# A change to a kernel

A Trainium2 kernel in raw Bass. Each change is traced through the code before it is run; then its result is given, and at the end why.

## The kernel

This version passes the check below. Parts that the changes do not touch are left out, as marked.

~~~python
import concourse.bass as bass
from concourse import mybir
from contextlib import ExitStack
B, D, H, HD = 4, 256, 16, 16
P = 128
G = D // P
TB = 128
CH = 32
NC = TB // CH
N = B * TB
KC = 4
HIST = KC - 1
# ... lines 13 to 33 left out
        bank = banks[turn % len(banks)]
# ... lines 35 to 39 left out
        bank, use = self.place[name, i]
# ... lines 41 to 43 left out
        bank, use = self.place[name, i]
# ... lines 45 to 51 left out
    def wait(self, engine, back=0):
# ... lines 53 to 61 left out
def stages(j, NB):
    on = {s: j + ahead for s, ahead in (("A", 2), ("B", 1), ("C", 0), ("P", -1)) if 0 <= j + ahead < NB}
# ... lines 64 to 66 left out
def network_kernel(nc, x, wproj, wo, wdelta, wb_state, wgate, wc_state, wshared, wexp, wquant, sel,
                   ident, heads, mean, drow, brow, gbrow, convw, onorm, alog, bdelta, lower, out):
    T = x.shape[1]
    NB = T // TB
    HALVES = 2
    FIRST = NB * 11 // 16
    NR = 4
    CAP = B * FIRST * TB + TILE
    NTH = [B * TB * blocks * TOPK // TILE + E - 1 for blocks in (FIRST, NB - FIRST)]
# ... lines 76 to 81 left out
    with ExitStack() as ctx:
# ... lines 83 to 89 left out
        identity = sb("identity", [P, P])
# ... lines 91 to 117 left out
        zeros = sb("zeros", [P, 2 * D])
# ... lines 119 to 157 left out
        before = sb1("before", [P, P])
# ... lines 159 to 165 left out
        stats, mv, std, off = ({ph: sb1(f"{name}_{ph}", [P, NC] + tail) for ph in ("pre", "route")}
# ... lines 167 to 185 left out
        SL = (NTH[1] + LAG - 30) // (FIRST - 2)
# ... lines 187 to 214 left out
        for ph in ("tail", "quant"):
            for room, name, tail in ((stats, "stats", [6]), (mv, "mv", [2]), (std, "std", []), (off, "off", [])):
                room[ph] = sb(f"{name}_{ph}", [P, NC] + tail)
        ps = ctx.enter_context(nc.psum_tensor("ps", [P, 8, 512], F32))
        ST, AP, RU, QP = 3, 4, 6, 7
# ... lines 220 to 227 left out
        s_var, s_ln, s_std, s_off, s_xn = ({ph: sem(f"{name}_{ph}") for ph in PHASES}
                                           for name in ("s_var", "s_ln", "s_std", "s_off", "s_xn"))
        s_init = sem("s_init")
        s_aneg = sem("s_aneg")
        s_later = sem("s_later")
        s_skip = sem("s_skip")
        s_ready = sem("s_ready")
        s_wqr = sem("s_wqr")
        s_hist = sem("s_hist")
        s_conv = sem("s_conv")
        s_silu = sem("s_silu")
        s_sq = sem("s_sq")
        s_n2s = sem("s_n2s")
        s_nln = sem("s_nln")
        s_norm = sem("s_norm")
        s_kn = sem("s_kn")
        s_prod = sem("s_prod")
        s_kne = sem("s_kne")
        s_ap = sem("s_ap")
        s_apf = sem("s_apf")
        s_tt = sem("s_tt")
        s_r = sem("s_r")
        s_qs = sem("s_qs")
        s_kt = sem("s_kt")
        s_bv = sem("s_bv")
        s_oT = sem("s_oT")
        s_rev = sem("s_rev")
        s_tr = sem("s_tr")
        s_uev = sem("s_uev")
        s_ku = sem("s_ku")
        s_pu = sem("s_pu")
        s_sev = sem("s_sev")
        s_oev = sem("s_oev")
        s_osq = sem("s_osq")
        s_ored = sem("s_ored")
        s_oln = sem("s_oln")
        s_orn = sem("s_orn")
        s_on = sem("s_on")
        s_took = sem("s_took")
        s_idx = sem("s_idx")
        s_idx_y = sem("s_idx_y")
        s_x1 = sem("s_x1")
        s_scat = sem("s_scat")
        s_dA, s_dB, s_dP, s_dT = (sem(f"s_d{n}") for n in "ABPT")
        s_tabf = sem("s_tabf")
        s_tab = sem("s_tab")
        s_ztab = sem("s_ztab")
        s_zero = sem("s_zero")
        s_ends = [sem(f"s_ends{h}") for h in range(HALVES)]
        s_xt = [sem(f"s_xt{n}") for n in range(NX)]
        s_wr = [sem(f"s_wr{n}") for n in range(NW)]
        s_2s = sem("s_2s")
        s_ys = [sem(f"s_ys{n}") for n in range(NY)]
        s_x3 = [sem(f"s_x3{n}") for n in range(NX3)]
        s_yg = [sem(f"s_yg{n}") for n in range(4)]
        s_comb = sem("s_comb")
        s_spi = sem("s_spi")
        s_sp = sem("s_sp")
        s_da = sem("s_da")
        s_hs = sem("s_hs")
        s_store = sem("s_store")
        s_d3, s_dq = sem("s_d3"), sem("s_dq")
        constants = ((identity[:], ident), (a_log[:], alog),
                     (o_norm[:], onorm), (w_proj[:], wproj), (conv_w[:], convw), (ones_head[:], heads),
                     (w_o[:], wo), (w_gate[:], wgate), (gbias_row[:], gbrow), (lower_tri[:], lower),
                     (w_shared[:], wshared), (bias_row[:, 0:D], brow[0:1, :]),
                     (bias_row[:, D:2 * D], brow[0:1, :]),
                     (ones_mean[:], mean), (b_delta[:], bdelta))
        later = ((qa0.rearrange("p (o d) -> p o d", d=D), wquant), (w_delta[:], wdelta), (w_bs[:], wb_state), (d_diag[:].rearrange("p k d -> p (k d)"), drow))
        later += tuple((w_cs[32 * b:32 * b + 32, :], wc_state[32 * b:32 * b + 32, b * D:(b + 1) * D])
                           for b in range(B))
        ALL_CONST = 16 * len(constants)
        ALL_LATER = 16 * len(later)
        CHUNKS = NC * NB
        SENT = 16 * NC * TOPK
        block = ctx.enter_context(nc.Block())
        def quad(b):
            return slice(32 * b, 32 * b + 32)
        def by_quadrant(dram, sbuf):
            for b in range(B):
                yield dram[b].rearrange("(c t) d -> t c d", t=CH), sbuf[quad(b)]
        @block.tensor
# ... lines 310 to 316 stand in the diff
                    pe.wait_ge(s_xe[bank], use)
                return bank
            def done(last, bank):
                last.then_inc(s_xf[bank], 1)
            banks = (0, 1, 2)
            def turn_rows(name, i, src, *gs):
                for g in gs or range(G):
                    bank = into(f"{name}{g}", i)
                    for c in range(NC):
                        last = pe.transpose(ps[:, bank, c * P:(c + 1) * P], src[:, c, g * P:(g + 1) * P],
                                            identity[:])
                    done(last, bank)
            def pairs(i, c):
                pe.wait_ge(s_kne, 2 * (i + 1))
                pe.wait_ge(s_prod, i + 1)
                pe.wait_ge(s_apf, NC * i + c)
                for b in range(B):
                    for e in range(2):
                        for g in range(G):
                            at = slice(b * TB + c * CH, b * TB + (c + 1) * CH)
                            for q in range(4):
                                last = pe.matmul(ps[quad(q), AP + g, b * 128 + e * 64:b * 128 + e * 64 + 64],
                                                 kne[quad(q), e, g, at], nq[quad(q), i % 2, :, g, at],
                                                 start=True, stop=True)
                last.then_inc(s_ap, 1)
            def from_state(j, c):
                n = NC * j + c
                pe.wait_ge(s_prod, j + 1)
                pe.wait_ge(s_sev, n + 1)
                if n:
                    pe.wait_ge(s_uev, n)
                    pe.wait_ge(s_oev, n)
                for kind, bank in ((0, RU), (1, QP)):
                    for g in range(G):
                        for b in range(B):
                            for q in range(4):
                                last = pe.matmul(ps[quad(q), bank, 32 * (4 * g + b):32 * (4 * g + b) + 32],
                                                 nq[quad(q), j % 2, kind, g, b * TB + c * CH:b * TB + (c + 1) * CH],
                                                 s_sb[quad(q), g, b, :], start=kind == 0 or (g == 0 and b == 0),
                                                 stop=kind == 0, skip_group_check=kind == 1)
                    if kind == 0:
                        last.then_inc(s_r, 1)
                last.then_inc(s_qs, 1)
            def solved(j, c):
                n = NC * j + c
                pe.wait_ge(s_rev, n + 1)
                pe.wait_ge(s_tt, 2 * j + c // 2 + 1)
                for u in range(H):
                    for q in range(4):
                        last = pe.matmul(ps[quad(q), RU, D + u * HD:D + (u + 1) * HD],
                                         tt[quad(q), c // 2, :, (c % 2) * H + u],
                                         r_sb[quad(q), u * HD:(u + 1) * HD], start=True, stop=True)
                last.then_inc(s_tr, 1)
            def to_state(j, c):
                n = NC * j + c
                pe.wait_ge(s_uev, n + 1)
                pe.wait_ge(s_kt, j + 1)
                for g in range(G):
                    for b in range(B):
                        for q in range(4):
                            last = pe.matmul(ps[quad(q), ST, 32 * (4 * g + b):32 * (4 * g + b) + 32],
                                             kt[quad(q), j % 2, g, b, c, :],
                                             u_sb[quad(q), 32 * (4 * g + b):32 * (4 * g + b) + 32],
                                             start=False, stop=True, skip_group_check=True)
                last.then_inc(s_ku, 1)
            def to_output(j, c):
                n = NC * j + c
                pe.wait_ge(s_uev, n + 1)
                pe.wait_ge(s_apf, n + 1)
                for u in range(H):
                    for q in range(4):
                        last = pe.matmul(ps[quad(q), QP, u * HD:(u + 1) * HD], pt[quad(q), j % 2, c, u, :],
# ... lines 389 to 394 stand in the diff
            def project(i, *ns):
                for n in ns:
                    w, g = n // G, n % G
                    ring.emptied(pe, "XT0", i)
                    ring.emptied(pe, "XT1", i)
                    bank = into(f"PROJ{n}", i)
                    for k in range(G):
                        last = pe.matmul(ps[:, bank, :], w_proj[:, k, w, g * P:(g + 1) * P], xT[:, k, :],
                                         start=k == 0, stop=k == G - 1)
                    done(last, bank)
            def norms(i, *ns):
                for n in ns:
                    bank = into(f"NORM{n}", i)
                    pe.wait_ge(s_sq, 4 * i + n + 1)
                    done(pe.matmul(ps[:, bank, :], ones_head[:], sq[:, n, :], start=True, stop=True), bank)
            def attention(p, *ms):
                pe.wait_ge(s_oT, p + 1)
                for m in ms:
                    bank = into(f"WO{m}", p)
                    for c in (2 * m, 2 * m + 1):
                        for k in range(G):
                            last = pe.matmul(ps[:, bank, (c % 2) * D:(c % 2 + 1) * D], oT[:, k, c * P:(c + 1) * P],
                                             w_o[:, k, :], start=k == 0, stop=k == G - 1)
                    done(last, bank)
            def route_turn(p, g):
                pe.wait_ge(s_xn["route"], p + 1)
                turn_rows("RT", p, xn_r[:, p % NR], g)
            def logits(p):
                bank = into("LG", p)
                ring.emptied(pe, "RT0", p)
                ring.emptied(pe, "RT1", p)
                for c in range(NC):
                    for k in range(G):
                        last = pe.matmul(ps[:, bank, c * E:(c + 1) * E], xT1[:, k, c * P:(c + 1) * P],
                                         w_gate[:, k, :], start=k == 0, stop=k == G - 1)
                done(last, bank)
            def shared_up(p, name, part, n):
                ring.emptied(pe, "RT0", p)
                ring.emptied(pe, "RT1", p)
                bank = into(f"{name}{n}", p)
                for k in range(G):
                    at = part * G * EI + k * EI
                    last = pe.matmul(ps[:, bank, :], w_shared[:, n, at:at + EI], xT1[:, k, :],
                                     start=k == 0, stop=k == G - 1)
                done(last, bank)
            def shared_down(p, *ms):
                ring.emptied(pe, "SU0", p)
                ring.emptied(pe, "SU1", p)
                for m in ms:
                    bank = into(f"SD{m}", p)
                    for c in (2 * m, 2 * m + 1):
                        for n in range(SHARED):
                            last = pe.matmul(ps[:, bank, (c % 2) * D:(c % 2 + 1) * D], h_s[:, n, c * P:(c + 1) * P],
                                             w_shared[:, n, 2 * G * EI:], start=n == 0, stop=n == SHARED - 1)
                    done(last, bank)
            def ranks(p):
                pe.wait_ge(s_took, p + 1)
                bank = into("RK", p)
                pe.matmul(ps[:, bank, 0:NC * E], before[:], took[:].rearrange("p c e -> p (c e)"),
                          start=True, stop=False)
                done(pe.matmul(ps[:, bank, 0:NC * E], ones_all[:], macc[:, 0:NC, :].rearrange("p c e -> p (c e)"),
                               start=False, stop=True), bank)
            def tables(h):
                bank = into("CN", h)
                done(pe.matmul(ps[:, bank, 0:E], ones_all[:], macc[:, NC, :], start=True, stop=True), bank)
                if h:
                    slots(2)
                pe.wait_ge(s_tabf, h + 1)
                bank = into("TB", h)
                done(pe.transpose(ps[0:8, bank, 0:P], tab_f[:].rearrange("p w q -> p (w q)"), identity[:]), bank)
            for j in range(-2, NB):
                on = stages(j, NB)
                a, b_, p = on.get("A"), on.get("B"), on.get("P")
                A, Bs, C, Ps = a is not None, b_ is not None, "C" in on, p is not None
                if C:
# ... lines 470 to 479 stand in the diff
                if Bs:
                    pairs(b_, 2)
                if C:
                    to_state(j, 0)
                if A:
                    input_turn(a, 0)
                    input_turn(a, 1)
                if Bs:
                    pairs(b_, 3)
                if Ps:
                    route_turn(p, 1)
                if A:
                    project(a, 2)
                if C:
                    to_output(j, 0)
                if A:
                    project(a, 3)
                if C:
                    from_state(j, 1)
                if A:
                    project(a, 0)
                    project(a, 5)
                if Ps:
                    route_turn(p, 0)
                if A:
                    project(a, 1)
                if C:
                    solved(j, 1)
                if Ps:
                    shared_up(p, "SG", 0, 0)
                if C:
                    to_state(j, 1)
                if Ps:
                    shared_up(p, "SU", 1, 0)
                if C:
                    to_output(j, 1)
                if A:
                    project(a, 7)
                    project(a, 4)
                if Ps:
                    shared_up(p, "SG", 0, 1)
                if C:
                    from_state(j, 2)
                if Ps:
                    logits(p)
                    shared_up(p, "SU", 1, 1)
                if C:
                    solved(j, 2)
                if A:
                    project(a, 6)
                if C:
                    to_state(j, 2)
                    to_output(j, 2)
                if A:
                    norms(a, 0)
                if C:
                    from_state(j, 3)
                if A:
                    norms(a, 1)
                    norms(a, 3)
                if C:
                    solved(j, 3)
                if A:
                    norms(a, 2)
                if Ps:
                    ranks(p)
                if C:
                    to_output(j, 3)
                    to_state(j, 3)
# ... lines 549 to 554 stand in the diff
                pe.wait_ge(s_xt[t % NX], 16 * (t // NX + 1))
                bank = into("T", t)
                for k in range(G):
                    for r in range(2):
                        last = pe.transpose(ps[:, bank, k * TILE + r * P:k * TILE + (r + 1) * P],
                                            xt[:, t % NX, r, k * P:(k + 1) * P], identity[:])
                done(last, bank)
            def up_tile(t):
                pe.wait_ge(s_wr[t % NW], 16 * (t // NW + 1))
                ring.emptied(pe, "T", t)
                bank = into("GU", t)
                for half in range(2):
                    for k in range(G):
                        at = half * G * EI + k * EI
                        last = pe.matmul(ps[:, bank, half * TILE:(half + 1) * TILE], wr[:, t % NW, at:at + EI],
                                         xT2[:, t % NH, k, :], start=k == 0, stop=k == G - 1)
                done(last, bank)
            def down_tile(t):
                ring.emptied(pe, "GU", t)
                bank = into("YT", t)
                for r in range(2):
                    last = pe.matmul(ps[:, bank, r * D:(r + 1) * D], h2[:, t % NH, r * P:(r + 1) * P],
                                     wr[:, t % NW, 2 * G * EI:], start=True, stop=True)
                done(last, bank)
            def slots(n):
                for _ in range(n):
                    t = next(tiles, None)
                    if t is None:
                        return
                    if t < NT:
                        up_tile(t)
                    if t >= LAG:
                        down_tile(t - LAG)
                    if t + 2 < NT:
                        turn_tile(t + 2)
            p = NB - 1
            pe.wait_ge(s_sev, CHUNKS + 1)
            pe.wait_ge(s_apf, CHUNKS)
            pe.wait_ge(s_uev, CHUNKS)
            pe.wait_ge(s_oev, CHUNKS)
            tiles = iter(range(NT + LAG))
            turn_tile(0)
            turn_tile(1)
            slots(2)
            attention(p, 0)
            attention(p, 1)
            slots(3)
            route_turn(p, 1)
            route_turn(p, 0)
            slots(1)
            shared_up(p, "SG", 0, 0)
            shared_up(p, "SU", 1, 0)
            shared_up(p, "SG", 0, 1)
            logits(p)
            shared_up(p, "SU", 1, 1)
            slots(4)
            ranks(p)
            shared_down(p, 0)
            shared_down(p, 1)
            slots(4)
            tables(1)
            slots(NTH[0] - EARLY)
            def delta_turns(i):
                pe.wait_ge(s_xn["tail"], i + 1)
                turn_rows("XT3", i, xa)
            def deltas(i):
                ring.emptied(pe, "XT30", i)
                ring.emptied(pe, "XT31", i)
                for g in range(G):
                    bank = into(f"DP{g}", i)
                    for k in range(G):
                        last = pe.matmul(ps[:, bank, :], w_delta[:, k, g * P:(g + 1) * P], xT3[:, k, :],
                                         start=k == 0, stop=k == G - 1)
                    done(last, bank)
            def inputs(i):
                bank = into("MB", i)
                for b in range(B):
                    for k in range(G):
                        pe.matmul(ps[quad(b), bank, TB:2 * TB], w_bs[:, k, :],
                                  xT3[:, k, :].rearrange("p (c b t) -> p b c t", c=NC, b=B)[:, b],
# ... lines 635 to 649 left out
            def quant_rows(i, *ms):
                for m in ms:
                    bank = into(f"QO{m}", i)
                    pe.matmul(ps[:, bank, :], ones_all[0:1, :], bias_row[0:1, :], start=True, stop=False,
                              skip_group_check=True)
# ... lines 655 to 659 left out
                    for c in (2 * m, 2 * m + 1):
                        for k in range(G):
                            last = pe.matmul(ps[:, bank, (c % 2) * D:(c % 2 + 1) * D],
                                             quantT[:, k, c * P:(c + 1) * P], w_quant[:, k, :],
                                             start=False, stop=True, skip_group_check=True)
                    done(last, bank)
            def skips(i):
                for m in range(2):
                    bank = into(f"Y{m}", i)
                    for c in (2 * m, 2 * m + 1):
                        for k in range(G):
                            at = (c % 2) * D + k * P
                            pe.matmul(ps[:, bank, at:at + P], xT3[:, k, c * P:(c + 1) * P], d_diag[:, k, :],
                                      start=c % 2 == 0 and k == 0, stop=False, skip_group_check=True)
            def outputs(i):
                pe.wait_ge(s_hs, i + 1)
                for m in range(2):
                    bank = ring.place[f"Y{m}", i][0]
                    for c in (2 * m, 2 * m + 1):
                        for b in range(B):
                            last = pe.matmul(ps[quad(b), bank, (c % 2) * D:(c % 2 + 1) * D],
                                             hs[quad(b), c * CH:(c + 1) * CH], w_cs[quad(b), :],
                                             start=False, stop=True, skip_group_check=True)
                    done(last, bank)
            pe.wait_ge(s_wqr, 1)
            for g in range(G):
                bank = into(f"WQ{g}", 0)
                for n in range(G):
                    last = pe.transpose(ps[:, bank, n * P:(n + 1) * P],
                                        qa0[:, n * D + g * P:n * D + (g + 1) * P], identity[:])
# ... lines 690 to 702 left out
            for i in range(NB):
# ... lines 704 to 724 left out
                if i == FIRST - 2:
# ... lines 726 to 730 left out
        def _(sp):
# ... lines 732 to 743 left out
                if i < NB:
                    for src, dst in by_quadrant(x[:, i * TB:(i + 1) * TB, :], x_res):
                        sp.dma_start(dst, src).then_inc(s_xres, 16)
            load_x(0)
            load_x(1)
            load_res(0)
            sp.wait_ge(s_init, 1)
            for h in range(HALVES):
                for n in range(E):
                    sp.dma_start(xs[h][E * CAP + n * TILE:E * CAP + (n + 1) * TILE, :]
                                 .rearrange("(p r) d -> p (r d)", r=2), zeros[:]).then_inc(s_zero, 16)
            def clear_end(h, e):
                sp.wait_ge(s_ztab, h + 1)
                at = sp.value_load(ztab[0:1, h, e:e + 1], min_val=0, max_val=ROWS - TILE)
                sp.dma_start(xs[h][bass.ds(at, TILE), :].rearrange("(p r) d -> p (r d)", r=2), zeros[:])\
                    .then_inc(s_ends[h], 16)
            load_x(2)
            load_x(3)
            for j in range(1, NB):
                if j + 3 < NB:
                    load_x(j + 3)
                load_res(j)
                if j == FIRST + 1:
                    for e in range(E):
                        clear_end(0, e)
            sp.wait_ge(s_tab, 1)
            sp.wait_ge(s_ku, CHUNKS)
            sp.wait_ge(s_pu, CHUNKS)
            sp.wait_ge(s_oev, CHUNKS)
            sp.wait_ge(s_sev, CHUNKS + 1)
            sp.wait_ge(s_zero, 16 * HALVES * E)
            sp.wait_ge(s_ends[0], 16 * E)
            sp.wait_ge(s_scat, SENT * FIRST)
            def load_tile(t):
                h, n = (0, t) if t < NTH[0] else (1, t - NTH[0])
                at = sp.value_load(tab[n // P:n // P + 1, h, n % P:n % P + 1], min_val=0, max_val=ROWS - TILE)
                if t >= NX:
                    ring.filled(sp, "T", t - NX)
                sp.dma_start(xt[:, t % NX].rearrange("p r d -> p (r d)"),
                             xs[h][bass.ds(at, TILE), :].rearrange("(p r) d -> p (r d)", r=2))\
                    .then_inc(s_xt[t % NX], 16)
                q = 4 + n // P
                e = sp.value_load(tab[q:q + 1, h, n % P:n % P + 1], min_val=0, max_val=E - 1)
                if t >= NW:
                    ring.filled(sp, "YT", t - NW)
                sp.dma_start(wr[:, t % NW, :], wexp[bass.ds(e, 1), :, :].rearrange("o p w -> p (o w)"))\
                    .then_inc(s_wr[t % NW], 16)
            for t in range(NT):
                if t == NTH[0]:
                    sp.wait_ge(s_ends[1], 16 * E)
                    sp.wait_ge(s_scat, SENT * NB)
                load_tile(t)
                if t == EARLY + 8:
                    load_res(NB)
                    for dst, src in later:
                        sp.dma_start(dst, src).then_inc(s_later, 16)
                if t % 4 == 3 and 0 <= t // 4 - EARLY // 2 < E:
                    clear_end(1, t // 4 - EARLY // 2)
            sp.wait_ge(s_store, 64 * NB)
        @block.gpsimd
        def _(pool):
            for i in range(NB):
                pool.wait_ge(s_idx, i + 1)
                for c in range(NC):
                    for k in range(TOPK):
                        sent = (NC * i + c) * TOPK + k
                        if sent:
                            pool.wait_ge(s_scat, 16 * sent)
                        nc.gpsimd.indirect_dma_start(
                            xs[int(i >= FIRST)][:, :], bass.IndirectOffsetOnAxis(idx[:, i % NR, c, k:k + 1], 0),
                            xn_r[:, i % NR, c, :], None).then_inc(s_scat, 16)
            pool.wait_ge(s_idx_y, NB)
            fetched = 0
            for i in range(NB):
                h = int(i >= FIRST)
                if i in (0, FIRST):
                    for n in range(NY):
                        pool.wait_ge(s_ys[n], 16 * (-(-(sum(NTH[:h + 1]) - n) // NY)))
                for c in range(NC):
                    n = NC * i + c
# ... lines 824 to 830 stand in the diff
                            yg[:, n % NG, k, :], None,
                            ys[h][:, :], bass.IndirectOffsetOnAxis(idx_y[:, i, c, k:k + 1], 0))\
                            .then_inc(s_yg[fetched % 4], 16)
                        fetched += 1
        @block.scalar
        def _(act):
            CONV_ORDER = (2, 3, 0, 1, 4, 5)
            def root(ph, i):
                nc.scalar.preload_act_table_set(LOG_EXP)
                act.wait_ge(s_var[ph], NC * (i + 1))
                nc.scalar.activation(std[ph][:], mv[ph][:, :, 1], ACT.Ln, bias=eps5_col[:]).then_inc(s_ln[ph], 1)
                act.wait_ge(s_ln[ph], i + 1)
                nc.scalar.activation(std[ph][:], std[ph][:], ACT.Exp, scale=-0.5).then_inc(s_std[ph], 1)
            def rows(ph, i, dst, src):
                act.wait_ge(s_off[ph], i + 1)
                for c in range(NC):
                    last = nc.scalar.activation(dst[:, c, :], src[:, c, :], ACT.Identity, bias=off[ph][:, c:c + 1],
                                                scale=std[ph][:, c:c + 1])
                last.then_inc(s_xn[ph], 1)
            def input_rows(i):
                act.wait_ge(s_prod, i)
                rows("pre", i, xn, x_in)
            def route_rows(p):
                if p >= NR:
                    act.wait_ge(s_scat, SENT * (p - NR + 1))
                rows("route", p, xn_r[:, p % NR], x_res)
            def tail_rows(i):
                if i:
                    ring.filled(act, "XT31", i - 1)
                rows("tail", i, xa, x3[:, i % NX3])
            def empty(name, i, dst, func=ACT.Copy, **more):
                bank = ring.filled(act, name, i)
                src = ps[:, bank, :]
                if len(dst.shape) == 3:
                    src = src.rearrange("p (c d) -> p c d", c=dst.shape[1])
                nc.scalar.activation(dst, src, func, **more).then_inc(s_xe[bank], 1)
            act.wait_ge(s_const, ALL_CONST)
            nc.scalar.activation(a_neg[:], a_log[:], ACT.Exp).then_inc(s_aneg, 1)
            def key_halves(i):
                act.wait_ge(s_kn, i + 1)
                if i:
                    act.wait_ge(s_ap, NC * i)
                for e in range(2):
                    nc.scalar.activation(kne[:, e], conv[:, G:2 * G, :], ACT.Copy, scale=par[:, e:e + 1])\
                        .then_inc(s_kne, 1)
            def new_rows(j, c):
                n = NC * j + c
                act.wait_ge(s_pu, n + 1)
                if j >= 2:
                    act.wait_ge(s_oT, j - 1)
                nc.scalar.activation(o[:, j % 2, :, c].rearrange("p g b m -> p g (b m)"),
                                     ps[:, QP, 0:D].rearrange("p (g n) -> p g n", g=G), ACT.Copy).then_inc(s_oev, 1)
            def new_values(j, c):
                n = NC * j + c
                act.wait_ge(s_tr, n + 1)
                if n:
                    act.wait_ge(s_pu, n)
                    act.wait_ge(s_ku, n)
                nc.scalar.activation(u_sb[:], ps[:, RU, D:2 * D], ACT.Copy).then_inc(s_uev, 1)
            def history(i):
                nc.scalar.activation(raw[:, :, :, 0:HIST], raw[:, :, :, TB:TB + HIST], ACT.Copy).then_inc(s_hist, 1)
                act.wait_ge(s_hist, i + 1)
            def raws(i, *ns):
                for n in ns:
                    bank = ring.filled(act, f"PROJ{n}", i)
                    if i:
                        act.wait_ge(s_bv, i)
                    by_chunk = ps[:, bank, :].rearrange("p (c b t) -> p b c t", c=NC, b=B)
                    nc.scalar.activation(conv[:, n, :].rearrange("p (b c t) -> p b c t", b=B, c=NC), by_chunk,
                                         ACT.Copy, scale=conv_w[:, n // G, n % G, HIST:])
                    nc.scalar.activation(raw[:, n, :, HIST:].rearrange("p b (c t) -> p b c t", c=NC), by_chunk,
                                         ACT.Copy).then_inc(s_xe[bank], 1)
            def betas(i, *gs):
                act.wait_ge(s_prod, i)
                for g in gs:
                    bank = ring.filled(act, f"PROJ{3 * G + g}", i)
                    nc.scalar.activation(beta[:, g, :].rearrange("p (b c t) -> p b c t", b=B, c=NC),
                                         ps[:, bank, :].rearrange("p (c b t) -> p b c t", c=NC, b=B), ACT.Sigmoid)\
                        .then_inc(s_xe[bank], 1)
            def silus(i, *ns):
# ... lines 911 to 955 left out
            for j in range(-2, NB):
                on = stages(j, NB)
                a, b_, p = on.get("A"), on.get("B"), on.get("P")
                A, Bs, C, Ps = a is not None, b_ is not None, "C" in on, p is not None
# ... lines 960 to 966 left out
                if C:
# ... lines 968 to 977 left out
                if C:
# ... lines 979 to 991 left out
                if C:
# ... lines 993 to 997 left out
                if C:
# ... lines 999 to 1007 left out
                if C:
# ... lines 1009 to 1011 left out
                if C:
# ... lines 1013 to 1020 left out
                if C:
# ... lines 1022 to 1026 left out
                if C:
# ... lines 1028 to 1046 left out
            def slots(n):
                for _ in range(n):
# ... lines 1049 to 1137 left out
            for i in range(NB):
# ... lines 1139 to 1157 left out
                if i == FIRST - 2:
# ... lines 1159 to 1164 left out
        def _(dve):
# ... lines 1166 to 1229 left out
            V.memset(zeros[:], 0.0).then_inc(s_init, 1)
# ... lines 1231 to 1248 left out
            sI.did(V.tensor_reduce(eye[:], identity[:].rearrange("p (q t) -> p t q", t=CH), AX.X, ALU.add))
            sI.did(V.tensor_reduce(s_mask[:], ones_head[:].rearrange("p (q t) -> p t q", t=2 * HD), AX.X, ALU.add))
            sI.did(V.tensor_tensor_scan(upto[:], ones_all[:], identity[:], zero_col[:], ALU.mult, ALU.add))
# ... lines 1252 to 1255 left out
            sI.did(V.tensor_tensor(before[:], upto[:], identity[:], ALU.subtract))
# ... lines 1257 to 1351 left out
            def right_side(j, c):
# ... lines 1353 to 1355 left out
                V.tensor_tensor(r_sb[:].rearrange("p (n m) -> p n m", m=2 * HD),
                                ps[:, RU, 0:D].rearrange("p (n m) -> p n m", m=2 * HD),
                                bv[:, j % 2, :, :, c, :].rearrange("p g b m -> p (g b) m"), ALU.add).then_inc(s_rev, 1)
            def new_state(j, c):
# ... lines 1360 to 1362 left out
                V.tensor_tensor(s_sb[:].rearrange("p g b m -> p (g b) m"),
                                ps[:, ST, 0:D].rearrange("p (n m) -> p n m", m=2 * HD),
# ... lines 1365 to 1518 left out
            for j in range(-2, NB):
                on = stages(j, NB)
                a, b_, p = on.get("A"), on.get("B"), on.get("P")
                A, Bs, C, Ps = a is not None, b_ is not None, "C" in on, p is not None
                if C:
# ... lines 1524 to 1540 left out
                if C:
# ... lines 1542 to 1549 left out
                if C:
# ... lines 1551 to 1557 left out
                if C:
# ... lines 1559 to 1567 left out
                if C:
# ... lines 1569 to 1575 left out
                if C:
# ... lines 1577 to 1579 left out
                if C:
# ... lines 1581 to 1588 left out
                if C:
# ... lines 1590 to 1598 left out
            def rows_of_y(p):
                h = int(p >= FIRST)
# ... lines 1601 to 1619 left out
            def slots(n):
                for _ in range(n):
# ... lines 1622 to 1644 left out
            for p in range(NB):
                if p == NB - 1:
                    dve.wait_ge(s_later, ALL_LATER)
                    V.tensor_tensor(d_diag[:], d_diag[:], identity[:].unsqueeze(1).broadcast_to([P, G, P]), ALU.mult)\
# ... lines 1649 to 1719 left out
            for i in range(NB):
# ... lines 1721 to 1737 left out
                if i == FIRST - 2:
# ... lines 1739 to 1745 left out
def kernel(**inputs):
# ... lines 1747 to 1757 left out
    ct = np.zeros((B, 32, B, D), np.float32)
# ... lines 1759 to 1801 left out
~~~

## The check

Each version is built for the chip and then run in the instruction-level simulator with its race detector on. The run must end, and the outputs must be finite and agree with the reference within bounds. A version can fail by a data race, a semaphore race, a deadlock, NaN or inf, wrong values, a read of memory that it has not written, or a refusal by the build. The simulator fills memory that was never written with NaN and refuses most reads of bytes that still belong to an earlier tile.

## Change 1, to the kernel above

~~~diff
--- before.py
+++ after.py
@@ -310,7 +310,7 @@
         def _(pe):
             pe.wait_ge(s_const, ALL_CONST)
             pe.wait_ge(s_ready, 1)
-            pe.matmul(ps[:, ST, 0:D], identity[:], zeros[:, 0:D], start=True, stop=True)
+            pe.matmul(ps[:, ST, :], identity[:], zeros[:], start=True, stop=True)
             def into(name, i):
                 bank, use = ring.take(name, i, TILE_BANKS.get(name, banks))
                 if use:
@@ -389,6 +389,10 @@
                                          u_sb[quad(q), u * HD:(u + 1) * HD], start=False, stop=True,
                                          skip_group_check=True)
                 last.then_inc(s_pu, 1)
+            def idle_work(n):
+                for _ in range(n):
+                    pe.matmul(ps[:, ST, D:2 * D], identity[:], zeros[:, 0:D], start=False, stop=True,
+                              skip_group_check=True)
             def input_turn(i, g):
                 pe.wait_ge(s_xn["pre"], i + 1)
                 turn_rows("XT", i, xn, g)
@@ -470,10 +474,12 @@
                     from_state(j, 0)
                 if Bs:
                     pairs(b_, 0)
+                    idle_work(2)
                 if C:
                     solved(j, 0)
                 if Bs:
                     pairs(b_, 1)
+                    idle_work(2)
                 if Ps:
                     attention(p, 0)
                     attention(p, 1)
@@ -549,6 +555,8 @@
                 if Ps:
                     shared_down(p, 0)
                     shared_down(p, 1)
+                if C:
+                    idle_work(4)
                 if "H" in on:
                     tables(on["H"])
             def turn_tile(t):
@@ -824,7 +832,7 @@
                     if n >= NG:
                         pool.wait_ge(s_comb, n - NG + 1)
                     for k in range(TOPK):
-                        landed = fetched - (3 if i < FIRST else 2)
+                        landed = fetched - (3 if i < FIRST or c in (0, 3) else 2)
                         if landed >= 0:
                             pool.wait_ge(s_yg[landed % 4], 16 * (landed // 4 + 1))
                         nc.gpsimd.indirect_dma_start(
~~~

### Trace

1. Hunks in order.
 - The opening matmul now covers `ps[:, ST, :]`, all 512 columns of bank 3, with `zeros[:]` as moving operand.
 - `idle_work(n)` is new: `n` matmuls into `ps[:, ST, D:2 * D]`, with `start=False`, no wait and no increment.
 - `idle_work(2)` follows `pairs(b_, 0)` and `pairs(b_, 1)`.
 - `idle_work(4)` stands at the end of each trip with `C`, after `to_state(j, 3)` and the optional `shared_down`.
 - The gather throttle on `s_yg` becomes `fetched - 3` also for `c in (0, 3)` once `i >= FIRST`.

2. Is the wide opening matmul legal? `zeros` is `[P, 2 * D]`, so 512 columns. The output is 512 fp32 = 2048 bytes, exactly one bank. `V.memset(zeros[:], 0.0).then_inc(s_init, 1)` fills the whole tile. PE waits on `s_ready`, whose increment is left out, but the old matmul already read the first half of that same single memset. No new producer is involved. This part closes.

3. Do the idle matmuls disturb the state sum? Columns 256..511 are not the state's 0..255. `start=False` clears no written-bits. The wide opening matmul wrote these columns, so adding zero to zero stays finite. In arithmetic the state is untouched. Column overlap closes on `D:2 * D`.

4. Can the first two placements meet a reader of bank 3? DVE's `new_state` reads `ps[:, ST, 0:D]`. At j=1, `from_state(1, 0)` has n=4 and `pe.wait_ge(s_sev, n + 1)` asks for 5. By the numbering of these waits, that means the update after chunk 3 has finished. The next accumulation into ST is `to_state(1, 0)`, later on PE than `idle_work(2)` after both `pairs`. No state read is outstanding there. At j=-1 no recurrence has started. These placements close on the `s_sev` wait.

5. Is the tail placement ordered in the same way? At j=0 `P` would be -1, so `Ps` is false and no `shared_down` stands between. PE's order is `to_output(0, 3)`, `to_state(0, 3)`, `idle_work(4)`. `to_state` ends in `last.then_inc(s_ku, 1)`, making `s_ku` 4. The next PE wait on `s_sev` is in `from_state(1, 0)`, after the four idle matmuls. They issue with no wait on the read of the new state.

6. Which read is meant? The printed DVE instruction takes `ps[:, ST, 0:D]` with all 128 partitions into `s_sb`. `from_state(1, 0)` needs that result with `s_sev >= 5`. The read must follow `to_state(0, 3)`, and must precede `from_state(1, 0)`. The idle matmuls occupy precisely that interval. `new_state`'s own waits are left out, but no new increment exists by which DVE could wait for `idle_work` to end.

7. Do disjoint columns save it? The Trainium skill's PSUM page says a TensorE write and a VectorE access to one bank and quadrant at once raise a collision, disjoint columns included. Both accesses cover all four quadrants of bank 3. The hazard exists at j=0 and recurs on every `C` trip. Middle trips add `shared_down(p, 0)` and `(p, 1)`, whose ring waits need not order `new_state`; the last trip has the same form.

8. Does the later `pe.wait_ge(s_sev, CHUNKS + 1)` help? It stands after the whole loop, behind every `idle_work(4)`. It orders later users of the bank, not these writes. The suspicion of step 5 stands.

9. Gather throttle. There are four semaphores. Taking `TOPK` as 2 for illustration, the last fetch of c=0, number f-1, waits for f-4. The first of c=1, number f, waits for f-2, so f-3 is skipped. Fetch f+1 waits for f-1 and reuses the semaphore of f-3. The DMA page says completion is not FIFO per issuing engine, and f-3's own count is not awaited here. The `s_comb` wait covers f-3 if `NG` is at most 2, but `NG` is left out. The old code had that step down only at `i == FIRST`, beside the `s_ys` waits. Whether this is a semaphore race stays open on the printed lines; it is reached only in the final phase.

10. The ranking puts the bank 3 conflict first. It arises at the first recurrence trip, and its missing order is visible: nothing separates `idle_work(4)` from DVE's read after `s_ku`. The throttle comes later and depends on an unseen size. Forecast: the race detector should report an unordered PE write and DVE read on PSUM bank ST.

Verdict before the run: it fails with a data race (chance of passing: 10 in 100).

### Result

The version failed with a data race.

~~~text
PsumBankConflict: PSUM bank conflict (core 0): DVE READ(ps) and the earlier PE WRITE(ps) both use PSUM bank 3, partitions 0-31, and nothing orders them: the earlier instruction is PE instruction #1505 and engine DVE is only synchronized with PE instructions through #1501.
Prior Instruction I-1725 :  PE Matmult out=[dt.float32@ps_set+1792:[[4096, 128], [1, 256]]] in=[dt.float32@zeros_set:[[512, 128], [1, 256]], dt.float32@identity_set:[[128, 128], [1, 128]]] start_tensor_calc=False stop_tensor_calc=True tile_size=(128, 128) tile_position=(0, 0) 
Current Instruction I-50874 : DVE TensorTensor wait:S[s_qs]>=4 out=[dt.float32@s_sb_set:[[256, 128], [1, 256]]] in=[dt.float32@ps_set+1536:[[4096, 128], [1, 256]], dt.float32@s_mask_set:[[32, 128], [0, 8], [1, 32]]] op=AluOpType.mult  update:S[s_sev]++1
~~~

## Trying a fix

Steps 5 to 7 found it: PE #1505 writes `ps_set+1792`, bank 3 from column 256; the DVE read at `ps_set+1536` is synchronized only through #1501. The four matmuls must precede `to_state(j, 3)`. Step 9's skipped `s_yg` wait is mended too, since `NG` is unseen.

~~~diff
--- before.py
+++ after.py
@@ -551,4 +551,5 @@
                     ranks(p)
                 if C:
+                    idle_work(4)
                     to_output(j, 3)
                     to_state(j, 3)
@@ -556,6 +557,4 @@
                     shared_down(p, 0)
                     shared_down(p, 1)
-                if C:
-                    idle_work(4)
                 if "H" in on:
                     tables(on["H"])
@@ -834,4 +833,6 @@
                     for k in range(TOPK):
                         landed = fetched - (3 if i < FIRST or c in (0, 3) else 2)
+                        if i >= FIRST and c == 1 and k == 0:
+                            pool.wait_ge(s_yg[(landed - 1) % 4], 16 * ((landed - 1) // 4 + 1))
                         if landed >= 0:
                             pool.wait_ge(s_yg[landed % 4], 16 * (landed // 4 + 1))
~~~

`from_state(j, 3)` has waited for the state read of chunk 2, so the moved matmuls follow it, and the `s_ku` increment after them orders the next read. The added gather wait counts a fetch already issued, so it cannot deadlock, and every fetch is now awaited before its semaphore is reused. What remains is the left-out code: another reader of bank 3, or a gather order that depends on the old throttle. Chance of passing: 88 in 100.

The patched version passed the check.

The run confirms the patch as a whole; it was not run on a chip. Moving `idle_work(4)` cures the fault and gives up its overlap with the state read. "must precede `to_state(j, 3)`" is too strong: a PE wait for `s_sev` of `NC * (j + 1) + 1` before the old place would also order it, left-out DVE order permitting. The `s_yg` wait guards against an unseen `NG`, may be more than needed, and is unproven alone.

## Why change 1 failed

The deciding rule, from the message and the Trainium skill's PSUM page: engines must be ordered per bank and quadrant, and separate columns do not help. Before the change, the printed PE writes to ST in the loop over `j` were those of `to_state`, behind `from_state`'s `s_sev` wait. By that page, accesses that overlap in time on a chip raise a collision error, and the read can return wrong data.

The trace in hindsight. The trace's forecast was right, and steps 5 to 7 decided it. Steps 4 and 6 leaned on left-out waits of `new_state`; the message shows one of them, and its pairing with the `s_sev` update supports the numbering in step 4. DVE's wait on `s_ku`, on which the patch rests, is not printed; the message's #1501, just before the four matmuls that end at #1505, fits the last matmul of `to_state(0, 3)`, which raises `s_ku`.

Step 9 took `TOPK` as 2 for illustration and left `NG` open. The patched version keeps the `c in (0, 3)` throttle but adds a wait at its step down, and the first run stopped at the bank conflict. Neither run shows whether the throttle alone would race. Step 9 also left out that, without the added wait, the next printed wait on that semaphore counts both fetches; a semaphore race would need a left-out wait for the count of f-3 alone.

To carry over. When filler matmuls are added to a PSUM bank another engine uses, find that engine's reads and writes on both sides of the filler, in any column of the quadrants that the filler writes. The filler must be ordered after the last such access before it, for example by a PE wait, and the next such access must be ordered after the filler, for example by a signal that PE raises behind it. Finishing the bank's accumulation on PE is not enough.
